# A change to a kernel

A Trainium2 kernel in raw Bass. Each change is traced through the code before it is run; then its result is given, and at the end why.

## The inputs

The reference program's inputs, by name, type and shape:

~~~text
L0_attn_x: float32 [4, 1024, 128]
L0_attn_Wz0: float32 [128, 128]
L0_attn_bz0: float32 [128]
L0_attn_Wh0: float32 [128, 128]
L0_attn_bh0: float32 [128]
L0_attn_Wz1: float32 [128, 128]
L0_attn_bz1: float32 [128]
L0_attn_Wh1: float32 [128, 128]
L0_attn_bh1: float32 [128]
L0_ffn_slot_init: float32 [64, 128]
L0_ffn_w1: float32 [256, 64]
L0_ffn_b1: float32 [64]
L0_ffn_w2: float32 [64, 64]
L0_ffn_b2: float32 [64]
L0_ffn_tau: float32 [1]
L0_ffn_Wih: float32 [384, 128]
L0_ffn_Whh: float32 [384, 128]
L0_ffn_bih: float32 [384]
L0_ffn_bhh: float32 [384]
L0_ffn_wq: float32 [128, 32]
L0_ffn_bq: float32 [32]
L0_ffn_wk: float32 [128, 32]
L0_ffn_bk: float32 [32]
L0_ffn_wv: float32 [128, 128]
L0_ffn_bv: float32 [128]
L0_ffn_ln_g: float32 [128]
L0_ffn_ln_b: float32 [128]
L0_ffn_wvp: float32 [128, 128]
L0_ffn_bvp: float32 [128]
L0_ffn_wo: float32 [128, 128]
L0_ffn_bo: float32 [128]
L1_attn_Wq: float32 [128, 128]
L1_attn_bq: float32 [128]
L1_attn_Wk: float32 [128, 128]
L1_attn_bk: float32 [128]
L1_attn_Wv: float32 [128, 128]
L1_attn_bv: float32 [128]
L1_attn_Wo: float32 [128, 128]
L1_attn_bo: float32 [128]
L1_attn_sample_idx: int32 [35]
L1_ffn_gate_w: float32 [2, 128]
L1_ffn_w1: float32 [2, 128, 512]
L1_ffn_b1: float32 [2, 512]
L1_ffn_w2: float32 [2, 512, 128]
L1_ffn_b2: float32 [2, 128]
L1_ffn_sw1: float32 [128, 512]
L1_ffn_sb1: float32 [512]
L1_ffn_sw2: float32 [512, 128]
L1_ffn_sb2: float32 [128]
L2_attn_Wq: float32 [128, 1024]
L2_attn_bq: float32 [1024]
L2_attn_Wk: float32 [128, 1024]
L2_attn_bk: float32 [1024]
L2_attn_Wv: float32 [128, 1024]
L2_attn_bv: float32 [1024]
L2_attn_Wo: float32 [1024, 128]
L2_attn_bo: float32 [128]
L2_ffn_router_w: float32 [8, 128]
L2_ffn_w13: float32 [8, 128, 512]
L2_ffn_w2: float32 [8, 256, 128]
L3_attn_norm_w: float32 [128]
L3_attn_skip_w: float32 [256, 128]
L3_attn_in_w: float32 [256, 128]
L3_attn_conv_w: float32 [256, 1, 4]
L3_attn_conv_b: float32 [256]
L3_attn_wd1: float32 [64, 256]
L3_attn_wd2: float32 [256, 64]
L3_attn_wd2_b: float32 [256]
L3_attn_wb: float32 [16, 256]
L3_attn_wc: float32 [16, 256]
L3_attn_A_log: float32 [256, 16]
L3_attn_W_D: float32 [256]
L3_attn_out_w: float32 [128, 256]
L3_ffn_Wr: float32 [128, 8]
L3_ffn_br: float32 [8]
L3_ffn_W1: float32 [8, 128, 512]
L3_ffn_b1: float32 [8, 512]
L3_ffn_W2: float32 [8, 512, 128]
L3_ffn_b2: float32 [8, 128]
~~~

## The kernel

This version passes the check below. Parts that the changes do not touch are left out, as marked.

~~~python
import numpy as np
import concourse.bass as bass
from concourse import mybir
from contextlib import ExitStack
F32 = mybir.dt.float32
FR = mybir.dt.float32r
I32 = mybir.dt.int32
ALU = mybir.AluOpType
ACT = mybir.ActivationFunctionType
AX = mybir.AxisListType.X
FILL = -3.0e38
NB, L, D = 4, 1024, 128
T = NB * L
NT = T // 128
CH = 512
NCH = T // CH
# ... lines 17 to 40 left out
    off, at, spans = 0, {}, []
# ... lines 42 to 51 left out
            off = keep
    return at, spans, off
class Semaphores:
    def __init__(self, make):
        self.make, self.idle, self.lent = make, [], []
    def __call__(self, name):
        s = self.idle.pop(0) if self.idle else [self.make(name), 0]
        self.lent.append(s)
        return s
    def keep(self):
        self.lent = []
    def end_stage(self):
        self.idle += self.lent
        self.lent = []
class Sig:
    def __init__(self, lent, keys):
        self.sem, first = lent
        self.keys, self.n = list(keys), 0
        self.place = {k: first + j + 1 for j, k in enumerate(self.keys)}
        assert len(self.place) == len(self.keys), "an event twice"
        lent[1] += len(self.keys)
    def __call__(self, key):
        assert self.keys[self.n] == key, (self.keys[self.n], key)
        self.n += 1
        return self.sem, 1
    def at(self, key):
        return self.sem, self.place[key]
class Eng:
    def __init__(self, eng):
        self.eng, self.passed = eng, {}
    def wait_ge(self, sem, n):
        if n > self.passed.get(id(sem), 0):
            self.eng.wait_ge(sem, n)
            self.passed[id(sem)] = n
class Arena:
    def __init__(self, mem, memr, size, at=0):
        self.mem, self.memr, self.size, self.o = mem, memr, size, at
    def __call__(self, cols, rows=128, dt=F32):
        assert self.o + cols <= self.size, ("arena", self.o + cols, self.size)
        v = (self.memr if dt == FR else self.mem)[0:rows, self.o:self.o + cols]
        self.o += cols
        return v.bitcast(dt) if dt == I32 else v
def g3(ap, n):
    return ap.rearrange("p (n k) -> p n k", n=n)
def spread(ap, k):
    return ap.unsqueeze(2).to_broadcast([ap.shape[0], ap.shape[1], k])
def ch(ap, i, k=CH):
    return ap[:, i * k:(i + 1) * k]
def tile(ap, i):
    return ap[:, i * 128:(i + 1) * 128]
def turns(takers, n):
    takers = list(takers)
    return {t: (j % n, takers[j - n] if j >= n else None) for j, t in enumerate(takers)}
def picked(plan, *steps):
    return [(s, a) for s, a in plan if s in steps]
def of(plan, step):
    return [a for s, a in plan if s == step]
def build(nc, wp, xT_d, sidx_d, cs_d, bkv_d, out_d):
    at, spans, WN = place()
    ctx = ExitStack()
    lone = lambda n: ctx.enter_context(nc.semaphore(n))
    sem = Semaphores(lone)
    s_w = [lone(f"s_w{i}") for i in range(len(GROUPS))]
# ... lines 115 to 120 stand in the diff
    mem = {}
    for name, n in (("W", WN), ("XT", T), ("XK", T), ("SM", SMN), ("TMP", TN)):
        mem[name] = nc.alloc_sbuf_tensor_at(name, [128, n], F32, offset=base)
        if name in ("W", "XK", "TMP"):
            mem[name + "r"] = nc.alloc_sbuf_tensor_at(name + "r", [128, n], FR, offset=base)
        base += (4 * n + 63) // 64 * 64
    W = mem["W"]
    XT, XK, SM = mem["XT"][:, :], mem["XK"][:, :], mem["SM"][:, :]
    PSALL = nc.alloc_psum_tensor("ps", [128, 4096], F32)[:, :]
    PS = [PSALL[:, i * 512:(i + 1) * 512] for i in range(8)]
    def w(name):
        r, o, c = at[name]
        return W[0:r, o:o + c]
    arena = lambda: Arena(mem["TMP"], mem["TMPr"], TN)
    arena_xk = lambda: Arena(mem["XK"], mem["XKr"], T)
    arena_w = lambda o, end: Arena(mem["W"], mem["Wr"], end, o)
    def mm(out, lhsT, rhs, start=True, stop=True, **k):
        return nc.tensor.matmul(out, lhsT, rhs, start=start, stop=stop, **k)
    def mm3(out, a, b, start=True, stop=True):
        mm(out, a[0], b[0], start, False)
        mm(out, a[0], b[1], False, False)
        return mm(out, a[1], b[0], False, stop)
    turn = lambda out, x, ident: nc.tensor.transpose(out, x, ident)
    def act(out, x, f, bias=0.0, scale=1.0, acc=None):
        if acc is None:
            return nc.scalar.activation(out, x, f, bias=bias, scale=scale)
        return nc.scalar.activation(out, x, f, bias=bias, scale=scale, accum_out=acc)
    acopy = lambda o, a: nc.scalar.copy(o, a)
    copy = lambda o, a: nc.vector.tensor_copy(o, a)
    tt = lambda o, a, b, op: nc.vector.tensor_tensor(o, a, b, op)
    ts = lambda o, a, s1, s2, op0, op1=None: (nc.vector.tensor_scalar(o, a, s1, s2, op0, op1) if op1 is not None
                                             else nc.vector.tensor_scalar(o, a, s1, None, op0))
    stt = lambda o, a, s, b, op0, op1: nc.vector.scalar_tensor_tensor(out=o, in0=a, scalar=s, in1=b, op0=op0, op1=op1)
    gtt = lambda o, a, b, op: nc.gpsimd.tensor_tensor(o, a, b, op)
    minus = lambda o, a, h: tt(o, a, h.bitcast(F32), ALU.subtract)
    eps = SM[:, 479:480]
    fences = [0]
    def fence():
        fences[0] += 1
        n = fences[0]
        def pe(e):
            nc.tensor.drain().then_inc(s_fence, 1)
            e.wait_ge(s_fence, 4 * n)
        def dve(e):
            nc.vector.drain().then_inc(s_fence, 1)
            e.wait_ge(s_fence, 4 * n)
        def scalar(e):
            nc.scalar.drain().then_inc(s_fence, 1)
            e.wait_ge(s_fence, 4 * n)
        def pool(e):
            nc.gpsimd.drain().then_inc(s_fence, 1)
            e.wait_ge(s_fence, 4 * n)
        return dict(pe=pe, dve=dve, act=scalar, pool=pool, n=n)
    XP = 4096 + 256
    xh_all, xl_all = mem["TMPr"][:, XP:XP + T], mem["TMPr"][:, XP + T:XP + 2 * T]
    LN_SRC = lambda k: XK if k == 5 else XT
    LN_ROUTE = {5: ("rwT", 3), 7: ("Wr", 6)}
    ln_plans = {}
    for k in range(1, 9):
        p = ln_plans[k] = [("centre", (k, 0)), ("centre", (k, 1))]
        for i in range(NCH):
            if i + 2 < NCH:
                p.append(("centre", (k, i + 2)))
# ... lines 184 to 206 left out
    def layernorm(k):
        ar = arena()
        junk = [ar(512) for _ in range(2)]
        ss, rs, sd = SM[:, 0:32], SM[:, 32:64], SM[:, 480:512]
        src, plan = LN_SRC(k), ln_plans[k]
# ... lines 212 to 238 left out
        def scalar(e):
            e.wait_ge(s_eps, 1)
            for step, (_, i) in plan:
                if step == "norm":
                    e.wait_ge(*ln_cen.at((k, i)))
                    for j in range(4):
                        c = 4 * i + j
                        r = act(tile(junk[i % 2], j), tile(pc[i % 4], j), ACT.Square, scale=128 ** -0.5, acc=ss[:, c:c + 1])
# ... lines 247 to 249 left out
                elif step == "back" and routed:
                    e.wait_ge(*ln_tr.at((k, i)))
                    acopy(ch(XT, i), pt[i % 3]).then_inc(*ln_xa((k, i)))
# ... lines 253 to 268 left out
        def sync(e):
            if last:
                for i in range(NCH):
                    e.wait_ge(*ln_xk.at((k, i)))
                    nc.sync.dma_start(out_d.rearrange("b (n p) d -> p (b n) d", p=128)[:, 4 * i:4 * i + 4, :],
                                      g3(ch(XK, i), 4)).then_inc(s_out, 16)
        return dict(pe=pe, dve=dve, act=scalar, sync=sync)
    def stage1():
        ar = arena()
# ... lines 278 to 293 left out
        before = lambda p, n: seq[p - n]
# ... lines 295 to 307 left out
        def scalar(e):
            e.wait_ge(s_w[0], 16)
            e.wait_ge(*bias.at("bh5"))
            for p, (l, i) in enumerate(seq):
# ... lines 312 to 315 left out
                act(Ba[p % 3], pz, ACT.Sigmoid, bias=nb[:, l:l + 1], scale=-1.0)
                act(Bz[p % 3], pz, ACT.Sigmoid, bias=b[:, 2 * l:2 * l + 1])
                act(Bs[p % 3], ph, ACT.Sigmoid, bias=b[:, 2 * l + 1:2 * l + 2]).then_inc(*sg((l, i)))
        def dve(e):
# ... lines 320 to 324 left out
            for p, (l, i) in enumerate(seq):
# ... lines 326 to 335 left out
                if l == 0:
                    h = ch(H1, i)
                    first = H1[:, i * 512 - 1:i * 512] if i % 2 else 0.5
                else:
                    h = Bh[i % 3]
                    first = Bh[(i - 1) % 3][:, 511:512] if i % 2 else 0.5
                    if i >= 3:
                        e.wait_ge(*added.at(i - 3))
                nc.vector.tensor_tensor_scan(h, a, g, first, ALU.mult, ALU.add).then_inc(*hs((l, i)))
        def pool(e):
            for i in range(NCH):
                e.wait_ge(*hs.at((1, i)))
                gtt(ch(XT, i), ch(XT, i), Bh[i % 3], ALU.add).then_inc(*added(i))
        return dict(pe=pe, dve=dve, act=scalar, pool=pool)
    def stage2():
        ar = arena()
# ... lines 352 to 366 left out
        s4 = slotT.unsqueeze(1).to_broadcast([128, 4, 64])
# ... lines 368 to 478 left out
        def scalar(e):
# ... lines 480 to 483 left out
            for i in range(NCH):
                e.wait_ge(*sub.at(i))
                act(c4(E, i), c4(E, i), ACT.Exp).then_inc(*ex(i))
            def alpha_rows(i):
                e.wait_ge(*trn.at(i))
                acopy(ch(aT, i), tbank(i)[0:64, :]).then_inc(*trc(i))
# ... lines 490 to 498 left out
            act(sc, sc, ACT.Exp, scale=32 ** -0.5).then_inc(*A("sexp"))
# ... lines 500 to 502 left out
            for b in range(NB):
                r = act(tile(jk, b), tile(PS[1][0:64, :], b), ACT.Square, scale=128 ** -0.5, acc=ss[:, b:b + 1])
# ... lines 505 to 509 left out
        def dve(e):
# ... lines 511 to 530 left out
            for i in range(NCH + 1):
                if i < NCH:
                    q, lg, r_ = q4(i), c4(Lg, i), c4(R, i)
                    e.wait_ge(*lgp.at(i))
                    tt(g3(lg, 4), g3(pl[i % 2], 4), w("b2r").unsqueeze(1).to_broadcast([128, 4, 64]), ALU.add).then_inc(*lga(i))
# ... lines 536 to 543 left out
                    tt(E3[:, q, :], Lg3[:, q, :], v8[:, q, 0:1].to_broadcast([128, 4, 64]), ALU.subtract).then_inc(*sub(i))
# ... lines 545 to 576 left out
            tt(g3(vK, 4), g3(PS[1][0:64, :], 4), w("bvr").unsqueeze(1).to_broadcast([64, 4, 128]), ALU.add).then_inc(*V("v"))
# ... lines 578 to 606 left out
        def pool(e):
            for i in range(NCH):
                e.wait_ge(*ex.at(i))
                e.wait_ge(*neq.at(i))
                gtt(c4(E, i), c4(E, i), c4(R, i), ALU.mult).then_inc(*kept(i))
        return dict(pe=pe, dve=dve, act=scalar, pool=pool)
    def stage3():
        ar = arena()
# ... lines 615 to 628 left out
        ar.o = mark
# ... lines 630 to 696 left out
        plan_b1, plan_b2, plan = [], [], []
        kv0 = keys_values(0)
        for _ in range(4):
# ... lines 700 to 711 left out
        for u in range(5 * NB):
            b, j = divmod(u, 5)
# ... lines 714 to 757 left out
        bank = lambda s, a: PS[5 + bank3[s, a][0]]
# ... lines 759 to 762 left out
        def measure_pe(e):
# ... lines 764 to 771 left out
            for step, a in plan_a:
# ... lines 773 to 776 left out
                elif step == "measure":
# ... lines 778 to 781 left out
                    if p >= 2:
                        e.wait_ge(*m_out.at(divmod(p - 2, 4)))
# ... lines 784 to 791 left out
        def side_pe(e, step, a):
# ... lines 793 to 798 left out
            elif step == "vmean":
# ... lines 800 to 804 left out
                mm(p[0:112, 128:256], xmean(a).to_broadcast([128, 112]), w("aWv"), True, False)
# ... lines 806 to 845 left out
        def unit_pe(e, step, u):
            b, j = divmod(u, 5)
# ... lines 848 to 891 left out
        def side_act(e, step, a):
            if step == "xk":
                if a:
                    e.wait_ge(*k_low.at((a - 1, 1)))
                act(KTb, ch(XT, a, L), ACT.Copy, scale=1.0 / 1024, acc=xmean(a))
                if a:
                    e.wait_ge(*ga_pe.at((a - 1, 1, 7)))
                acopy(XKs[0], ch(XK, a, L)).then_inc(*xk_act(a))
            elif step == "key":
# ... lines 901 to 908 left out
                acopy(ch(kt[0], i), ch(KTb, i)).then_inc(*k_high(a))
            elif step == "gathered":
# ... lines 911 to 915 left out
                acopy(Xs[:, u0 * 16:u1 * 16], bank("gather", a)[:, 0:(u1 - u0) * 16]).then_inc(*gx_act(a))
            elif step == "pos":
# ... lines 918 to 921 left out
                acopy(posB[i], bank(step, a)[0:112, :]).then_inc(*ps_act(a))
# ... lines 923 to 929 left out
        def unit_act(e, step, u):
            if step == "score":
                e.wait_ge(*sc_neg.at(u))
                act(PR, PSALL[0:112, 0:1024], ACT.Exp, bias=smax(u, 1), scale=8 ** -0.5, acc=smax(u, 2)).then_inc(*sc_exp(u))
            elif step == "ptile":
# ... lines 935 to 937 left out
                acopy(PTt[:, 0:448], PS[2][:, 0:448]).then_inc(*pt_act(u))
# ... lines 939 to 954 left out
        def side_dve(e, step, a):
# ... lines 956 to 962 left out
            elif step == "value":
# ... lines 964 to 967 left out
                tt(g3(ch(VKs[b % 2], i), 4), g3(bank(step, a), 4), w("abvr").unsqueeze(1).to_broadcast([128, 4, 128]), ALU.add).then_inc(*v_dve(a))
            elif step == "hot":
# ... lines 970 to 976 left out
                tt(hotb[k][:, 0:n].rearrange("p (u h) -> p u h", h=16), PK4[:, c, b, :].unsqueeze(1).to_broadcast([128, u1 - u0, 16]),
                   w("iotau")[:, o:o + n].rearrange("p (u h) -> p u h", h=16), ALU.is_equal).then_inc(*hot(a))
            elif step == "qproj":
# ... lines 980 to 984 left out
                stt(qb.rearrange("p (u h) -> p u h", h=16), bank(step, a)[:, 0:n].rearrange("p (u h) -> p u h", h=16),
                    w("abq"), hm.unsqueeze(1).to_broadcast([128, u1 - u0, 16]), ALU.add, ALU.mult).then_inc(*qp_sum(a))
# ... lines 987 to 1004 left out
        def unit_dve(e, step, u):
            b, j = divmod(u, 5)
# ... lines 1007 to 1035 left out
        def dve(e):
# ... lines 1037 to 1040 left out
            tt(g3(SO, 8), sif.unsqueeze(1).to_broadcast([128, 8, 35]), spread(w("tokid"), 35), ALU.is_equal).then_inc(*V("so"))
# ... lines 1042 to 1049 left out
            for step, a in plan_a:
                if step == "keys":
                    e.wait_ge(*V.at("ksum"))
                    tt(kv2(a)[:, :, 0:280].rearrange("p g (h s) -> p g h s", h=8),
                       ks[:, a * 35:(a + 1) * 35].unsqueeze(1).unsqueeze(1).to_broadcast([128, 2, 8, 35]),
                       hm2.unsqueeze(3).to_broadcast([128, 2, 8, 35]), ALU.mult)
                    ts(kv2(a)[:, :, 280:288], hm2, ksum[:, a:a + 1], None, ALU.mult).then_inc(*kbank(a))
                elif step == "measure":
                    n, j = a
                    b, i = divmod(n, 2)
# ... lines 1060 to 1092 left out
        def side_pool(e, step, a):
            if step == "xk":
                e.wait_ge(*xk_act.at(a))
                gtt(XKs[1], ch(XK, a, L), XKs[0].bitcast(F32), ALU.subtract).then_inc(*xk_low(a))
            elif step == "key":
# ... lines 1098 to 1100 left out
                gtt(ch(kt[1], i), ch(KTb, i), ch(kt[0], i).bitcast(F32), ALU.subtract).then_inc(*k_low(a))
        def pool(e):
            nc.gpsimd.dma_start(sidx, sidx_d.partition_broadcast(128)).then_inc(s_idx, 16)
# ... lines 1104 to 1109 left out
        return dict(pe=pe, dve=dve, act=scalar, pool=pool)
    def stage4():
        ar, ax = arena(), arena_xk()
# ... lines 1113 to 1123 left out
        plan, second, pend = [("x", 0), ("choose", 0)], [], []
# ... lines 1125 to 1187 left out
        def scalar(e):
            e.wait_ge(s_w[2], 16)
            for step, a in plan:
# ... lines 1191 to 1195 left out
                elif step == "parts" and odd(a):
# ... lines 1197 to 1199 left out
                    acopy(hb[nth[a] % 6][0], rb[nth[a] % 4]).then_inc(*c_act(a))
# ... lines 1201 to 1257 left out
        def pool(e):
            for step, a in plan:
                if step == "choose":
# ... lines 1261 to 1265 left out
                    gtt(l1x, xl.bitcast(F32), mask, ALU.mult).then_inc(*l1(a))
                    e.wait_ge(*l1.at(a))
                    gtt(l0x, xl.bitcast(F32), l1x.bitcast(F32), ALU.subtract).then_inc(*l0(a))
                elif step == "parts" and third(a):
                    h, l = hb[nth[a] % 6]
                    e.wait_ge(*high(a))
                    gtt(l, rb[nth[a] % 4], h.bitcast(F32), ALU.subtract).then_inc(*s_pool(a))
        return dict(pe=pe, dve=dve, act=scalar, pool=pool)
    def stage5():
        ar = arena()
# ... lines 1276 to 1292 left out
        dm = w("dmask").unsqueeze(1).unsqueeze(1).to_broadcast([128, 2, 2, 128])
# ... lines 1294 to 1316 left out
        plan = [("weights", 0), ("x", (0, 0)), ("x", (0, 1))]
# ... lines 1318 to 1353 left out
        S = range(NS)
# ... lines 1355 to 1364 left out
        bank = lambda s, a: PS[bank2[s, a][0]]
# ... lines 1366 to 1381 left out
        def pe(e):
            for step, a in plan:
# ... lines 1384 to 1404 left out
                elif step == "score":
                    m, c = divmod(a, 4)
# ... lines 1407 to 1416 left out
                elif step == "state":
                    m, c = divmod(a, 4)
# ... lines 1419 to 1427 left out
                elif step == "out":
                    m, c = divmod(a, 4)
# ... lines 1430 to 1461 left out
        def scalar(e):
            e.wait_ge(s_w[3], 16)
            for step, a in plan:
# ... lines 1465 to 1479 left out
                elif step == "value":
# ... lines 1481 to 1484 left out
                    act(k5(Ke)[:, c, :, 0, :], kk, ACT.Copy, scale=co[:, n:n + 1])
                    act(k5(Ke)[:, c, :, 1, :], kk, ACT.Copy, scale=co[:, 8 + n:9 + n]).then_inc(*v_act(a))
                elif step == "state":
# ... lines 1488 to 1491 left out
                    acopy(Sb[k], Sp[:, 0:260]).then_inc(*s_act(a))
                elif step == "oturn":
# ... lines 1494 to 1497 left out
                    acopy(ch(OT[0], h), PS[7]).then_inc(*t_act(a))
        def dve(e):
# ... lines 1500 to 1503 left out
            for step, a in plan:
# ... lines 1505 to 1542 left out
                elif step == "out":
                    m, c = divmod(a, 4)
# ... lines 1545 to 1573 left out
        def pool(e):
            e.wait_ge(s_cs, 16)
            for step, a in plan:
                if step == "query":
# ... lines 1578 to 1582 left out
                    gtt(ch(Qe, h), ch(Qr, h), ch(CS, i), ALU.mult).then_inc(*q_pool(a))
        def sync(e):
            e.wait_ge(s_fence, 4 * begun)
            nc.sync.dma_start(CS, cs_d).then_inc(s_cs, 16)
            nc.sync.dma_start(bvr, bkv_d[1:2, :].partition_broadcast(128)).then_inc(s_bv, 16)
        begun = fences[0]
        return dict(pe=pe, dve=dve, act=scalar, pool=pool, sync=sync)
    MOE = {6: dict(nu=4, nd=2, ahead=3, g=4), 8: dict(nu=4, nd=4, ahead=4, g=6)}
    def moe_plan(k):
        nd, ahead = MOE[k]["nd"], MOE[k]["ahead"]
        plan, second, pend, seen = [("row", (k, 0))], [], [], set()
# ... lines 1594 to 1621 left out
    ROUTE = {6: "logits max shifted sum reciprocal probs top pair pair_reciprocal first_fill first replaced taken kept scaled",
# ... lines 1623 to 1643 left out
    rows = of(moe_all, "row")
    mw_pe, mw_act, mw_dve = (Sig(sem("moe_row_" + n), rows) for n in ("pe", "high", "low"))
    sem.keep()
    def route_stage(k):
        nu, nd, g = MOE[k]["nu"], MOE[k]["nd"], MOE[k]["g"]
        ar, ax = arena(), arena_xk()
        lg, V8, pr, R, rp, cum = ax(256), ax(256), ax(NT * 16), ax(NT * 16), ax(256), ax(256)
# ... lines 1651 to 1656 left out
        m, s, s2 = SM[:, 96:128], SM[:, 128:160], SM[:, 160:192]
        l3, p3, v3, c3 = g3(lg, NT), g3(pr, NT)[:, :, 0:8], g3(V8, NT), g3(cum, NT)
# ... lines 1659 to 1672 left out
        def dve(e):
# ... lines 1674 to 1676 left out
            nc.vector.memset(pr, FILL).then_inc(*mr_dve((k, "prfill")))
# ... lines 1678 to 1680 left out
            else:
                tt(l3, g3(PS[7][:, 0:256], NT), w("brr").unsqueeze(1).to_broadcast([128, NT, 8]), ALU.add).then_inc(*mr_dve((k, "logits")))
# ... lines 1683 to 1693 left out
            for c in range(NT):
                r = nc.vector.max(V8[:, c * 8:c * 8 + 8], pr[:, c * 16:c * 16 + 8])
            r.then_inc(*mr_dve((k, "top")))
            e.wait_ge(*at_("top"))
            if k == 6:
                stt(s2, v3[:, :, 0], 1e-6, v3[:, :, 1], ALU.add, ALU.add).then_inc(*mr_dve((k, "pair")))
                e.wait_ge(*at_("pair"))
                nc.vector.reciprocal(s2, s2).then_inc(*mr_dve((k, "pair_reciprocal")))
                nc.vector.memset(rp, FILL).then_inc(*mr_dve((k, "first_fill")))
                e.wait_ge(*at_("first_fill"))
                copy(g3(rp, NT)[:, :, 0:2], v3[:, :, 0:2]).then_inc(*mr_dve((k, "first")))
                e.wait_ge(*at_("first"))
# ... lines 1706 to 1721 left out
            for c in range(NT):
                r = nc.vector.match_replace(R[:, c * 16:c * 16 + 16], rp[:, c * 8:c * 8 + 8], pr[:, c * 16:c * 16 + 16], FILL)
# ... lines 1724 to 1728 left out
            if k == 6:
                e.wait_ge(*at_("kept"))
                tt(w3, w3, spread(s2, 8), ALU.mult).then_inc(*mr_dve((k, "scaled")))
        def scalar(e):
            e.wait_ge(*at_("shifted"))
            act(lg, lg, ACT.Exp).then_inc(*mr_act(k))
        def pool(e):
            nc.gpsimd.memset(WT.bitcast(F32), 0.0).then_inc(*mr_zero(k))
        memory = dict(ar=ar, WT=WT, WK=WK, wb=wb, s8=s8, weights=weights, routed=(k, ROUTE[k].split()[-1]))
        return dict(dve=dve, act=scalar, pool=pool), memory
    def expert_stage(k, M):
        nu, nd, ahead = MOE[k]["nu"], MOE[k]["nd"], MOE[k]["ahead"]
        ar, ax = M["ar"], arena_xk()
# ... lines 1742 to 1752 left out
        plan = moe_plans[k]
# ... lines 1754 to 1766 left out
        def pe(e):
            for step, a in plan:
# ... lines 1769 to 1776 left out
                elif step == "gate":
# ... lines 1778 to 1781 left out
                    mm(PS[0], s8[:, x:x + 1].to_broadcast([40, 128]), ch(WT, i)[0:40, :]).then_inc(*mg_pe(a))
# ... lines 1783 to 1807 left out
        def scalar(e):
            for step, a in plan:
                if step == "row":
                    e.wait_ge(*mw_pe.at(a))
                    e.wait_ge(*mr_zero.at(k))
                    acopy(ch(WT, a[1])[0:8, :], PS[0][0:8, :]).then_inc(*mw_act(a))
                elif step == "gate":
# ... lines 1815 to 1817 left out
                    acopy(gb[gth[a] % 2], PS[0]).then_inc(*mg_act(a))
# ... lines 1819 to 1829 left out
                elif step == "parts" and (k == 6 or odd(a)):
# ... lines 1831 to 1833 left out
                    acopy(hb[nth[a] % NH][0], fb[nth[a] % 3] if k == 6 else rb[nth[a] % 4]).then_inc(*mo_hact(a))
# ... lines 1835 to 1876 left out
        def pool(e):
            for step, a in plan:
                if step == "parts" and odd(a):
                    h, l = hb[nth[a] % NH]
                    e.wait_ge(*high(a))
                    gtt(l, fb[nth[a] % 3] if k == 6 else rb[nth[a] % 4], h.bitcast(F32), ALU.subtract).then_inc(*mo_lpool(a))
                elif step == "down" and a[3] == nd - 1:
                    _, x, i, c = a
                    g, y = (k, x, i), ch(XT, i)
                    e.wait_ge(*mg_out.at(g))
                    if x:
                        e.wait_ge(*mg_add.at((k, x - 1, i)))
                    gtt(y, y, vb[gth[g] % 2], ALU.add).then_inc(*mg_add(g))
        return dict(pe=pe, dve=dve, act=scalar, pool=pool)
    def stage6():
        route, M = route_stage(6)
        return [route, expert_stage(6, M)]
    def norm_stage():
        ss, rs, sd, negA = SM[:, 0:32], SM[:, 32:64], SM[:, 212:244], SM[:, 244:276]
        ar = arena()
        junk = [ar(512) for _ in range(2)]
        q4 = lambda ap, i: ap[:, 4 * i:4 * i + 4]
        rms_sq, rms_sd, rms_rs, rms_x, rms_tr, rms_xt = (
            Sig(sem("s7_rms_" + n), range(NCH)) for n in ("squares", "deviation", "reciprocal", "normed", "turned", "rows"))
        aexp = Sig(sem("s7_decay_exp"), ("A",))
        def pe(e):
            for i in range(NCH):
                e.wait_ge(*rms_x.at(i))
                if i >= 2:
                    e.wait_ge(*rms_xt.at(i - 2))
                for j in range(4):
                    r = turn(tile(PS[i % 2], j), tile(XK, 4 * i + j), w("ident"))
                r.then_inc(*rms_tr(i))
        def scalar(e):
            e.wait_ge(s_w[5], 16)
            act(negA, w("Alog"), ACT.Exp).then_inc(*aexp("A"))
            for i in range(NCH):
                for j in range(4):
                    c = 4 * i + j
                    r = act(tile(junk[i % 2], j), tile(XK, c), ACT.Square, scale=128 ** -0.5, acc=ss[:, c:c + 1])
                r.then_inc(*rms_sq(i))
                e.wait_ge(*rms_sq.at(i))
                act(q4(sd, i), q4(ss, i), ACT.Sqrt, bias=eps).then_inc(*rms_sd(i))
        def dve(e):
            e.wait_ge(*aexp.at("A"))
            ts(negA, negA, -1.0, None, ALU.mult)
            def rows(i):
                e.wait_ge(*rms_tr.at(i))
                ts(ch(XK, i), PS[i % 2], w("normw"), None, ALU.mult).then_inc(*rms_xt(i))
            for i in range(NCH):
                x = ch(XK, i)
                e.wait_ge(*rms_sd.at(i))
                nc.vector.reciprocal(q4(rs, i), q4(sd, i)).then_inc(*rms_rs(i))
                e.wait_ge(*rms_rs.at(i))
                tt(g3(x, 4), g3(x, 4), spread(q4(rs, i), 128), ALU.mult).then_inc(*rms_x(i))
                if i:
                    rows(i - 1)
            rows(NCH - 1)
        return dict(pe=pe, dve=dve, act=scalar)
    def scan_stage():
        negA, car, carx = SM[:, 244:276], SM[:, 276:308], SM[:, 308:314]
        ar = arena()
        sets = [tuple(ar(1024) for _ in range(4)) for _ in range(2)]
# ... lines 1940 to 1949 stand in the diff
        def prepare(i):
            yield [("open", (i, 0))]
            yield [("gate", (i, 0))]
            yield [("last", (i, 0)), ("open", (i, 1))]
            yield [("shut", (i, 0)), ("gate", (i, 1))]
            yield [("last", (i, 1))]
            yield [("shut", (i, 1)), ("rank", i)]
            yield [("rank_out", i), ("bc", i)]
            yield [("delta", (i, 0)), ("bc_out", i)]
            yield [("softplus", (i, 0)), ("delta", (i, 1))]
            yield [("softplus", (i, 1))]
            yield [("explog", i)]
            yield [("dx", i)]
        plan = [x for y in prepare(0) for x in y]
        nxt = None
        for g in range(-2, GN + 1):
            if g + 2 < GN:
                plan.append(("head", g + 2))
            if 0 <= g + 1 < GN:
                plan.append(("decay", g + 1))
            if 0 <= g < GN:
                plan.append(("body", g))
            if 16 <= g and g % 16 == 1 or g == GN + 1:
                plan.append(("result", g // 16 - 1))
            if 0 <= g - 1 < GN:
                plan.append(("tail", g - 1))
                if (g - 1) % 16 == 15:
                    plan.append(("output", (g - 1) // 16))
            if g >= 0 and g % 16 == 1 and g // 16 + 1 < NCH:
                nxt = prepare(g // 16 + 1)
            if nxt is not None and g % 16 != 0:
                plan += next(nxt, [])
        plan.append(("result", NCH - 1))
        oe = of(plan, "open")
        const = Sig(sem("s7_constants"), ("conv", "zero", "bias", "select"))
        sk_pe, sk_act, in_pe, in_act, cx_act, cv_act = (
            Sig(sem("s7_" + n), oe) for n in ("skip_pe", "skip_tanh", "in_pe", "in_rows", "in_carried", "conv_first"))
        xe_act = Sig(sem("s7_in_start"), oe)
        gt_dve, t1_dve, t2_dve = (Sig(sem("s7_" + n), of(plan, "gate")) for n in ("skip_gate", "conv_1", "conv_2"))
        t3_dve, xt_act = (Sig(sem("s7_" + n), of(plan, "last")) for n in ("conv_3", "x_tanh"))
        xs_dve = Sig(sem("s7_x"), of(plan, "shut"))
        I = range(NCH)
        rk_pe, rk_dve, bc_pe, bh_dve, bc_dve, ex_act, ln_act, dl_dve, dx_pool, out_pe, res_dve = (
            Sig(sem("s7_" + n), I) for n in ("rank_pe", "rank", "bc_pe", "bc_high", "bc", "delta_exp", "delta_log", "delta", "dx", "out_pe", "out"))
        de_pe, mx_dve, ab_act = (Sig(sem("s7_delta_" + n), of(plan, "delta")) for n in ("pe", "max", "abs"))
# ... lines 1995 to 2001 stand in the diff
        for s, a in plan:
            if s == "open":
                takers += [("skip", a), ("in", a)]
            elif s in ("rank", "bc", "delta", "output"):
                takers.append((s, a))
        before = turns(takers, 1)
        let_go = {"skip": gt_dve, "in": in_act, "rank": rk_dve, "bc": bc_dve, "delta": ab_act, "output": res_dve}
        bank = lambda s, a: pr
        def bank_free(e, s, a):
            last = before[s, a][1]
            if last is not None:
                e.wait_ge(*let_go[last[0]].at(last[1]))
        def set_free(e, i):
            if i >= 2:
                e.wait_ge(*out_pe.at(i - 2))
        def pe(e):
            e.wait_ge(s_w[5], 16)
            for step, a in plan:
                if step == "open":
                    i, x = a
                    bank_free(e, "skip", a)
                    mm(bank("skip", a), tile(skT, x), ch(XK, i)).then_inc(*sk_pe(a))
                    bank_free(e, "in", a)
                    mm(bank("in", a), tile(inT, x), ch(XK, i)).then_inc(*in_pe(a))
                elif step == "rank":
                    bank_free(e, step, a)
                    e.wait_ge(*xs_dve.at((a, 1)))
                    for x in range(2):
                        r = mm(bank(step, a)[0:64, :], w("wd1T")[:, x * 64:(x + 1) * 64], ch(sets[a % 2][1], x), x == 0, x == 1)
                    r.then_inc(*rk_pe(a))
                elif step == "bc":
                    bank_free(e, step, a)
                    for x in range(2):
                        r = mm(bank(step, a)[0:32, :], w("wbcT")[:, x * 32:(x + 1) * 32], ch(sets[a % 2][1], x), x == 0, x == 1)
                    r.then_inc(*bc_pe(a))
                elif step == "delta":
                    i, x = a
# ... lines 2039 to 2056 stand in the diff
                elif step == "tail":
                    i, n = divmod(a, 16)
                    for x in range(2):
                        e.wait_ge(*hc_dve.at((a, x)))
                        if n == 0 and i:
                            e.wait_ge(*z_dve.at((i - 1, 1)))
                        mm(Yp[x], w("ident"), Cb[(2 * a + x) % 4], n == 0, n == 15).then_inc(*y_pe((a, x)))
                elif step == "output":
                    bank_free(e, step, a)
                    e.wait_ge(*zg_dve.at((a, 1)))
                    for x in range(2):
                        r = mm(bank(step, a), tile(w("outT"), x), ch(sets[a % 2][2], x), x == 0, x == 1)
                    r.then_inc(*out_pe(a))
        def carry(e, g, x):
            if g >= 0 and g // 16 % 2 == 0:
                j = x * 16 + g % 16
                e.wait_ge(*h_dve.at((g, x)))
                acopy(car[:, j:j + 1], Hb[(2 * g + x) % 4][:, 511:512]).then_inc(*c_act((g, x)))
        def scalar(e):
            e.wait_ge(s_w[5], 16)
            e.wait_ge(*const.at("bias"))
            for step, a in plan:
                if step == "open":
                    i, x = a
                    sk = ch(sets[i % 2][0], x)
                    cx = carx[:, 3 * x:3 * x + 3]
                    e.wait_ge(*sk_pe.at(a))
                    set_free(e, i)
                    act(sk, bank("skip", a), ACT.Tanh, scale=0.5).then_inc(*sk_act(a))
                    if i:
                        e.wait_ge(*t3_dve.at((i - 1, x)))
                        e.wait_ge(*cx_act.at((i - 1, x)))
                    acopy(xe[x][:, 0:3], zero if i % 2 == 0 else cx).then_inc(*xe_act(a))
                    e.wait_ge(*in_pe.at(a))
                    acopy(xe[x][:, 3:515], bank("in", a)).then_inc(*in_act(a))
                    e.wait_ge(*in_act.at(a))
                    acopy(cx, xe[x][:, 512:515]).then_inc(*cx_act(a))
                    if i:
                        e.wait_ge(*dl_dve.at(i - 1))
                    act(ch(ev, x), xe[x][:, 0:512], ACT.Identity, scale=cw[:, 4 * x:4 * x + 1], bias=cb[:, x:x + 1]).then_inc(*cv_act(a))
                elif step == "last":
                    i, x = a
                    e.wait_ge(*t3_dve.at(a))
                    act(ch(sets[i % 2][1], x), ch(ev, x), ACT.Tanh).then_inc(*xt_act(a))
                elif step == "softplus":
                    i, x = a
                    e.wait_ge(*mx_dve.at(a))
                    e.wait_ge(*xs_dve.at((i, x)))
                    act(ch(ev, x), bank("delta", a), ACT.Abs, bias=w("wd2b")[:, x:x + 1]).then_inc(*ab_act(a))
                elif step == "explog":
                    e.wait_ge(*ab_act.at((a, 1)))
# ... lines 2108 to 2118 stand in the diff
                    for x in range(2):
# ... lines 2120 to 2128 stand in the diff
            ts(cb, w("convb"), 0.5, None, ALU.mult).then_inc(*const("bias"))
            copy(s2, w("ss2")).then_inc(*const("select"))
            def tap(a, j):
                i, x = a
                v = ch(ev, x)
                return stt(v, xe[x][:, j:j + 512], cw[:, 4 * x + j:4 * x + j + 1], v, ALU.mult, ALU.add)
            for step, a in plan:
                if step == "gate":
                    i, x = a
                    sk = ch(sets[i % 2][0], x)
                    e.wait_ge(*sk_act.at(a))
                    stt(sk, sk, 1.0, bank("skip", a), ALU.add, ALU.mult).then_inc(*gt_dve(a))
                    e.wait_ge(*cv_act.at(a))
                    tap(a, 1).then_inc(*t1_dve(a))
                    e.wait_ge(*t1_dve.at(a))
                    tap(a, 2).then_inc(*t2_dve(a))
                elif step == "last":
                    e.wait_ge(*t2_dve.at(a))
                    tap(a, 3).then_inc(*t3_dve(a))
                elif step == "shut":
                    i, x = a
                    xs = ch(sets[i % 2][1], x)
                    e.wait_ge(*xt_act.at(a))
                    stt(xs, xs, 1.0, ch(ev, x), ALU.add, ALU.mult).then_inc(*xs_dve(a))
                elif step == "rank_out":
                    e.wait_ge(*rk_pe.at(a))
                    if a:
                        e.wait_ge(*de_pe.at((a - 1, 1)))
                    copy(d1, bank("rank", a)[0:64, :]).then_inc(*rk_dve(a))
                elif step == "bc_out":
                    BC, p = BCs[a % 2], bank("bc", a)
                    e.wait_ge(*bc_pe.at(a))
# ... lines 2161 to 2166 stand in the diff
                    e.wait_ge(*de_pe.at(a))
                    set_free(e, i)
                    ts(ch(sets[i % 2][2], x), bank("delta", a), w("wd2b")[:, x:x + 1], 0.0, ALU.add, ALU.max).then_inc(*mx_dve(a))
                elif step == "dx":
                    dl = sets[a % 2][2]
                    e.wait_ge(*ln_act.at(a))
                    e.wait_ge(*mx_dve.at((a, 1)))
                    tt(dl, dl, ev, ALU.add).then_inc(*dl_dve(a))
                elif step == "body":
                    i, n = divmod(a, 16)
                    for x in range(2):
                        q, j = 2 * a + x, x * 16 + n
                        first = 0.0 if i % 2 == 0 else car[:, j:j + 1]
                        e.wait_ge(*a_act.at((a, x)))
                        e.wait_ge(*u_pool.at((a, x)))
                        if a >= 2 and (a - 2) // 16 % 2 == 0:
                            e.wait_ge(*c_act.at((a - 2, x)))
                        if i % 2:
# ... lines 2185 to 2191 stand in the diff
                        e.wait_ge(*c_pe.at(a))
                        if a >= 2:
                            e.wait_ge(*y_pe.at((a - 2, x)))
                        tt(Cb[q % 4], pC[a % 2], Hb[q % 4], ALU.mult).then_inc(*hc_dve((a, x)))
                elif step == "output":
                    sk, xs, dl, dx = sets[a % 2]
                    for x in range(2):
                        z = ch(dl, x)
                        e.wait_ge(*y_pe.at((16 * a + 15, x)))
                        e.wait_ge(*a_act.at((16 * a + 15, 1)))
                        e.wait_ge(*dx_pool.at(a))
                        stt(z, ch(xs, x), w("WD")[:, x:x + 1], Yp[x], ALU.mult, ALU.add).then_inc(*z_dve((a, x)))
                        e.wait_ge(*z_dve.at((a, x)))
                        stt(z, z, 0.5, ch(sk, x), ALU.mult, ALU.mult).then_inc(*zg_dve((a, x)))
                elif step == "result":
                    x = ch(XT, a)
                    e.wait_ge(*out_pe.at(a))
                    stt(x, x, 2.0, bank("output", a), ALU.mult, ALU.add).then_inc(*res_dve(a))
        def pool(e):
            for step, a in plan:
                if step == "dx":
                    sk, xs, dl, dx = sets[a % 2]
                    e.wait_ge(*dl_dve.at(a))
                    gtt(dx, dl, xs, ALU.mult).then_inc(*dx_pool(a))
# ... lines 2216 to 2229 stand in the diff
        route, M = route_stage(8)
        return [route, expert_stage(8, M)]
    src, o = {}, 0
    for g, (a, b) in enumerate(spans):
        src[g] = o
        o += b - a
    weights = lambda g: nc.sync.dma_start(W[:, spans[g][0]:spans[g][1]], wp[:, src[g]:src[g] + spans[g][1] - spans[g][0]])
    def late_weights(n):
        def sync(e):
            e.wait_ge(s_fence, 4 * n)
            for g in (1, 2, 3):
                e.wait_ge(s_w[g], 16)
            weights(LATE).then_inc(s_w[LATE], 16)
        return sync
    stages = [stage1, stage2, stage3, stage4, stage5, stage6, stage7, stage8]
    parts = []
    for k in range(1, LAST + 1):
        s = stages[k - 1]()
        for part in (s if isinstance(s, list) else [s]):
            parts += [part, fence()]
        sem.end_stage()
        if k == 5:
            parts.append(dict(sync=late_weights(parts[-1]["n"])))
        parts += [layernorm(k), fence()]
    block = ctx.enter_context(nc.Block())
    @block.tensor
    def _(engine):
        e = Eng(engine)
        for part in parts:
            if "pe" in part:
                part["pe"](e)
    @block.vector
    def _(engine):
        e = Eng(engine)
        for part in parts:
            if "dve" in part:
                part["dve"](e)
    @block.scalar
    def _(engine):
        e = Eng(engine)
        for part in parts:
            if "act" in part:
                part["act"](e)
    @block.gpsimd
    def _(engine):
        e = Eng(engine)
        for part in parts:
            if "pool" in part:
                part["pool"](e)
    @block.sync
    def _(engine):
        e = Eng(engine)
        weights(0).then_inc(s_w[0], 16)
        for b in range(NB):
            nc.sync.dma_start(ch(XT, b, L), xT_d[:, b * L:(b + 1) * L]).then_inc(s_x[b], 16)
        for g in ORDER[1:]:
            weights(g).then_inc(s_w[g], 16)
        for part in parts:
            if "sync" in part:
                part["sync"](e)
        e.wait_ge(s_out, 16 * NCH)
    ctx.close()
# ... lines 2292 to 2319 left out
def kernel(**inputs):
    from concourse import bacc as _bacc
    from concourse.bass_utils import run_bass_kernel_spmd as _run
    I = {k: np.asarray(v) for k, v in inputs.items()}
    c, cs = constants()
    P = dict(c)
# ... lines 2326 to 2328 left out
    for l in range(2):
        P[f"Wz{l}"], P[f"Wh{l}"] = I[f"L0_attn_Wz{l}"].T, I[f"L0_attn_Wh{l}"].T
    P["b_l0a"] = np.stack([I["L0_attn_" + n] for n in ("bz0", "bh0", "bz1", "bh1")], 1)
    f = lambda n: I["L0_ffn_" + n]
# ... lines 2333 to 2340 left out
    f = lambda n: I["L1_attn_" + n]
# ... lines 2342 to 2344 left out
    f = lambda n: I["L1_ffn_" + n]
# ... lines 2346 to 2349 left out
    f = lambda n: I["L2_attn_" + n]
# ... lines 2351 to 2353 left out
    P["rwT"] = I["L2_ffn_router_w"].T
    P["w13"] = I["L2_ffn_w13"].transpose(1, 0, 2).reshape(128, -1)
    P["w2e"] = ck(I["L2_ffn_w2"].reshape(2048, 128))
    f = lambda n: I["L3_attn_" + n]
# ... lines 2358 to 2362 left out
    f = lambda n: I["L3_ffn_" + n]
# ... lines 2364 to 2374 left out
    x = I["L0_attn_x"]
    arrays = {
        "wp": np.ascontiguousarray(np.concatenate(cols, 1)),
        "xT": np.ascontiguousarray(x.reshape(T, D).T),
        "sidx": np.ascontiguousarray(I["L1_attn_sample_idx"].reshape(1, 35)),
        "cs": cs,
        "bkv": np.ascontiguousarray(np.stack([I["L2_attn_bk"], I["L2_attn_bv"]], 0)),
# ... lines 2382 to 2384 left out
    for k, a in arrays.items():
        h[k] = nc.dram_tensor(k, a.shape, mybir.dt.from_np(a.dtype), kind="ExternalInput").ap()
    out = nc.dram_tensor("out", (NB, L, D), F32, kind="ExternalOutput").ap()
# ... lines 2388 to 2390 left out
~~~

## The check

Each version is built for the chip and then run in the instruction-level simulator with its race detector on. The run must end, and the outputs must be finite and agree with the reference within bounds. A version can fail by a data race, a semaphore race, a deadlock, NaN or inf, wrong values, a read of memory that it has not written, or a refusal by the build. The simulator fills memory that was never written with NaN and refuses most reads of bytes that still belong to an earlier tile.

## Change 1, to the kernel above

~~~diff
--- before.py
+++ after.py
@@ -115,6 +115,8 @@
     s_x = [lone(f"s_x{b}") for b in range(NB)]
     s_idx, s_cs, s_bv, s_out = (lone(n) for n in ("s_idx", "s_cs", "s_bv", "s_out"))
     s_fence, s_eps = lone("s_fence"), lone("s_eps")
+    s_row, s_row_in = [lone(f"s_row{j}") for j in range(2)], [lone(f"s_row_in{j}") for j in range(4)]
+    rows_d = nc.dram_tensor("rows", (NCH, 16, CH), F32).ap()
     base = (nc.sbuf_base + 63) // 64 * 64
     SMN = 512
     TN = (nc.sbuf_usable_end - base) // 4 - WN - 2 * T - SMN - 64
@@ -1940,10 +1942,11 @@
         ev = ar(1024)
         xe = [ar(515), ar(515)]
         d1 = ar(512, 64)
-        Bb, Ub, Hb, Cb = ([ar(512) for _ in range(n)] for n in (3, 6, 4, 4))
-        pB, pC, Ab, Yp, pr = PS[0], PS[1:3], PS[3:5], PS[5:7], PS[7]
+        Bb, Ub, Hb, Cb = ([ar(512) for _ in range(n)] for n in (4, 6, 4, 4))
+        pC, Ab, Yp, pr = PS[1:3], (PS[0], PS[3], PS[4]), PS[5:7], PS[7]
         skT, inT, cw, cb = w("skT"), w("inT"), SM[:, 320:328], SM[:, 328:330]
         zero = SM[:, 330:333]
+        Bw = [ar(512, 16), ar(512, 16)]
         BCs = [ar(512, 64, FR), ar(512, 64, FR)]
         s2 = ar(32, 64, FR)
         GN = NCH * 16
@@ -1995,7 +1998,7 @@
         z_dve, zg_dve = (Sig(sem("s7_y_" + n), [(i, e) for i in I for e in range(2)]) for n in ("skip", "gated"))
         G = range(GN)
         GE = [(g, e) for g in G for e in range(2)]
-        b_pe, c_pe, b_act = (Sig(sem("s7_" + n), G) for n in ("b_pe", "c_pe", "b_rows"))
+        c_pe, raw_act = Sig(sem("s7_c_pe"), G), Sig(sem("s7_b_rows"), I)
         a_act, u_pool, h_dve, hc_dve, y_pe = (Sig(sem("s7_" + n), GE) for n in ("decay", "input", "state", "read", "y_sum"))
         c_act = Sig(sem("s7_carried"), [(g, e) for g, e in GE if g // 16 % 2 == 0])
         takers = []
@@ -2039,18 +2042,11 @@
                     bank_free(e, step, a)
                     e.wait_ge(*rk_dve.at(i))
                     mm(bank(step, a), tile(w("wd2T"), x), d1).then_inc(*de_pe(a))
-                elif step == "head":
+                elif step == "decay":
                     i, n = divmod(a, 16)
                     BC = BCs[i % 2]
                     e.wait_ge(*bc_dve.at(i))
                     e.wait_ge(*const.at("select"))
-                    if a:
-                        e.wait_ge(*b_act.at(a - 1))
-                    mm(pB, s2[:, n:n + 1].to_broadcast([64, 128]), BC).then_inc(*b_pe(a))
-                elif step == "decay":
-                    i, n = divmod(a, 16)
-                    BC = BCs[i % 2]
-                    e.wait_ge(*bc_dve.at(i))
                     if a >= 2:
                         e.wait_ge(*hc_dve.at((a - 2, 1)))
                     mm(pC[a % 2], s2[:, 16 + n:17 + n].to_broadcast([64, 128]), BC).then_inc(*c_pe(a))
@@ -2108,11 +2104,11 @@
                     act(ev, ev, ACT.Exp, scale=-1.0).then_inc(*ex_act(a))
                     e.wait_ge(*ex_act.at(a))
                     act(ev, ev, ACT.Ln, bias=1.0).then_inc(*ln_act(a))
-                elif step == "head":
-                    e.wait_ge(*b_pe.at(a))
-                    if a >= 3:
-                        e.wait_ge(*u_pool.at((a - 3, 1)))
-                    acopy(Bb[a % 3], pB).then_inc(*b_act(a))
+                elif step == "bc_out":
+                    e.wait_ge(*bc_pe.at(a))
+                    if a >= 2:
+                        e.wait_ge(s_row[a % 2], 16 * (a // 2))
+                    acopy(Bw[a % 2], bank("bc", a)[0:16, :]).then_inc(*raw_act(a))
                 elif step == "decay":
                     i, n = divmod(a, 16)
                     dl = sets[i % 2][2]
@@ -2120,9 +2116,9 @@
                         carry(e, a - 1, x)
                         q = 2 * a + x
                         e.wait_ge(*dl_dve.at(i))
-                        if q >= 2:
-                            e.wait_ge(*h_dve.at(GE[q - 2]))
-                        act(Ab[x], ch(dl, x), ACT.Exp, scale=negA[:, x * 16 + n:x * 16 + n + 1]).then_inc(*a_act((a, x)))
+                        if q >= 3:
+                            e.wait_ge(*h_dve.at(GE[q - 3]))
+                        act(Ab[q % 3], ch(dl, x), ACT.Exp, scale=negA[:, x * 16 + n:x * 16 + n + 1]).then_inc(*a_act((a, x)))
         def dve(e):
             ts(cw, w("convw"), 0.5, None, ALU.mult).then_inc(*const("conv"))
             nc.vector.memset(zero, 0.0).then_inc(*const("zero"))
@@ -2161,6 +2157,7 @@
                     set_free(e, a)
                     copy(BC[0:32, :], p[0:32, :]).then_inc(*bh_dve(a))
                     e.wait_ge(*bh_dve.at(a))
+                    e.wait_ge(*raw_act.at(a))
                     minus(BC[32:64, :], p[0:32, :], BC[0:32, :]).then_inc(*bc_dve(a))
                 elif step == "softplus":
                     i, x = a
@@ -2185,7 +2182,7 @@
                             e.wait_ge(*c_act.at((a - 16, x)))
                         if a >= 2:
                             e.wait_ge(*hc_dve.at((a - 2, x)))
-                        nc.vector.tensor_tensor_scan(Hb[q % 4], Ab[x], Ub[q % 6], first, ALU.mult, ALU.add).then_inc(*h_dve((a, x)))
+                        nc.vector.tensor_tensor_scan(Hb[q % 4], Ab[q % 3], Ub[q % 6], first, ALU.mult, ALU.add).then_inc(*h_dve((a, x)))
                     for x in range(2):
                         q = 2 * a + x
                         e.wait_ge(*h_dve.at((a, x)))
@@ -2216,14 +2213,25 @@
                 elif step == "head":
                     i, n = divmod(a, 16)
                     dx = sets[i % 2][3]
-                    e.wait_ge(*b_act.at(a))
+                    e.wait_ge(s_row_in[a % 4], 16 * (a // 4 + 1))
                     e.wait_ge(*dx_pool.at(i))
                     for x in range(2):
                         q = 2 * a + x
                         if q >= 6:
                             e.wait_ge(*h_dve.at(GE[q - 6]))
-                        gtt(Ub[q % 6], ch(dx, x), Bb[a % 3], ALU.mult).then_inc(*u_pool((a, x)))
-        return dict(pe=pe, dve=dve, act=scalar, pool=pool)
+                        gtt(Ub[q % 6], ch(dx, x), Bb[a % 4], ALU.mult).then_inc(*u_pool((a, x)))
+        def sync(e):
+            for step, a in plan:
+                if step == "bc_out":
+                    e.wait_ge(*raw_act.at(a))
+                    nc.sync.dma_start(rows_d[a], Bw[a % 2]).then_inc(s_row[a % 2], 16)
+                elif step == "head":
+                    i, n = divmod(a, 16)
+                    e.wait_ge(s_row[i % 2], 16 * (i // 2 + 1))
+                    if a >= 4:
+                        e.wait_ge(*u_pool.at((a - 4, 1)))
+                    nc.sync.dma_start(Bb[a % 4], rows_d[i, n:n + 1, :].partition_broadcast(128)).then_inc(s_row_in[a % 4], 16)
+        return dict(pe=pe, dve=dve, act=scalar, pool=pool, sync=sync)
     def stage7():
         return [norm_stage(), scan_stage()]
     def stage8():
~~~

### Trace

1. The diff, hunk by hunk.
 - Setup adds s_row0..1, s_row_in0..3 and the DRAM tensor rows_d (NCH, 16, CH) = (8, 16, 512).
 - The scan arena gives Bb 4 slots instead of 3 and adds Bw, two [16, 512] tiles. Ab becomes (PS[0], PS[3], PS[4]) and pB goes.
 - Signals: b_pe and b_act go; raw_act over range(8) arrives.
 - PE: the "head" matmul goes, and its wait on "select" moves to "decay".
 - ACT: "head" goes. "bc_out" copies bank PS[7] rows 0:16 to Bw. "decay" uses Ab[q % 3] and waits for h_dve q-3.
 - DVE: a raw_act wait before `minus`; the scan reads Ab[q % 3].
 - Pool: waits on s_row_in and reads Bb[a % 4].
 - Sync: a new program stores rows and loads broadcasts.

2. Ab ring. For q=0,1,2 ACT writes PS[0], PS[3], PS[4] with no q-3 wait. At q=3 it waits for `h_dve.at(GE[0])` and then writes PS[0], which scan 0 has read. At q=101 it waits for scan 98, and both use slot 2. At q=255 it waits for 252, slot 0. The scan reads `Ab[q % 3]` after `a_act.at((a, x))`. Does PS[0] have another owner? pC is PS[1:3], Yp is PS[5:7], pr is PS[7], and norm_stage's PS[0] lies behind a fence. While ACT writes slot q, DVE can only be in q-1 or q-2, which are other banks. The ring holds.

3. Could the q-3 wait make a cycle with carry? In decay(g+1), ACT runs `carry(e, a - 1, x)`, which waits for h_dve((g, x)). That scan needs a_act(g, x), already issued, c_act(g-2, x) from decay(g-1), and u_pool(g, x). None depends on decay(g+1), and the new wait for scan 2g or 2g-1 asks no more than this one in even chunks. No cycle there.

4. Bw and rows_d. ACT at a=0,1 writes Bw[0], Bw[1]. At a=2 it waits for s_row[0] >= 16, so store 0 has landed; at a=7 for s_row[1] >= 48, after stores 1, 3 and 5. Sync waits for raw_act(a) before each store. The load for chunk i waits for `s_row[i % 2], 16 * (i // 2 + 1)`: chunk 0 for 16, chunk 3 for 32, chunk 7 for 64. Each rows_d[i] is written once, so DRAM has no reuse hazard. The Trainium skill's DMA page says ordering between dependent DMAs comes from the full completion count, which this wait takes. Two stores on one s_row are never in flight together, because raw_act(i+2) follows ACT's wait for store i.

5. Bb. Loads 0..3 fill slots 0..3. Load 4 waits for u_pool((0, 1)), the last read of Bb[0]; load 64 for (60, 1); load 127 for (123, 1). Pool waits for s_row_in[0] >= 16 at a=0, >= 272 at a=64, and s_row_in[3] >= 512 at a=127. Since u_pool(a-4) follows Pool's wait on load a-4, one semaphore never counts two loads in flight. That closes partial DMA counts too.

6. Sync is outside the fences. Can it touch TMP early, or wait on a semaphore that a later stage increments? Its first wait is raw_act(0), which ACT gives only after the fence that follows norm_stage, so earlier TMP users are done. At the end, load 127 comes after all of sync's waits and Pool needs it before reaching its fence. Stores are finished before their loads issue. Recycled semaphores and TMP are therefore safe on both sides.

7. Deadlock around bc_out. PE issues bc(i), then delta(i, 0) waits for bc_dve(i) through bank_free. DVE's `minus` waits for raw_act(i), and ACT's copy needs only bc_pe(i) and an old store. ACT's earlier decay steps need DVE body steps that stand before bc_out in the plan. For chunk 1, prepare starts at g=1 and ends at g=12; head 16 stands at g=14, so sync meets bc_out(1) before it. For chunk 0 everything precedes head 0. The chain has no cycle.

8. Removed waits. PE's "head" held the select wait, now in decay. `bc_dve` is still waited for there. BC reuse is guarded by `set_free` on out_pe(a-2), after all c_pe of that chunk. ACT's lost wait on u_pool(a-3) protected Bb alone: Ub is guarded by h_dve q-6, dx is rewritten only after Pool's wait for `dl_dve`, which DVE gives after the body steps that waited for that set's u_pool, and xs is guarded through out_pe, itself after dx_pool and z.

9. Values. `s2[:, n]` picked B row n and `16 + n` picks C, matching Bw as rows 0:16. The select table's contents are left out. The raw fp32 row replaces a sum of high and low parts, which is closer to the source. rows_d[i, n:n+1, :] is [1, 512], broadcast to [128, 512] as sidx_d and bkv_d are. ACT may read PSUM and write SBUF; both DMAs touch SBUF and DRAM only.

10. PS[7] in bc_out has two readers. ACT runs `acopy(Bw[a % 2], bank("bc", a)[0:16, :])` after bc_pe; DVE runs `copy(BC[0:32, :], p[0:32, :])` after bc_pe and set_free. Does anything order them? The new raw_act wait stands after the DVE copy, before `minus`. So ACT's read and the first DVE read can overlap in one bank and quadrant, while `minus` is ordered. The Trainium skill's PSUM page says such a pair collides on silicon even when both read. As a memory dependence it is read against read, with no bytes changed; whether the detector reports it is not settled by the printed lines. This stays open.

11. Release of PS[7]: let_go["bc"] is bc_dve, after raw_act, so the next PE write into the bank follows both readers.

12. Space and counts. The arena grows by 512 + 1024 = 1536 columns to 8192+1024+1030+512+9216+1024+1024+32 = 22054. TN depends on WN, whose groups are left out, so the limit cannot be formed. Six semaphores are added outright and stage 7 borrows one fewer; the total against the limit cannot be formed either.

13. Forecast. Writes, reuse, DMA counts and the wait graph close. The riskiest new access is ACT's read of PS[7] beside DVE's first copy. Its release to PE is closed by `e.wait_ge(*raw_act.at(a))` before `minus`, but the overlap of the two reads is not ordered. If the detector counts read pairs in a bank, the first failure is B; otherwise the version should pass. Since neither access writes the bank, a pass is somewhat likelier.

Verdict before the run: it passes the check (chance of passing: 60 in 100).

### Result

The version failed with a data race.

~~~text
PsumBankConflict: PSUM bank conflict (core 0): Activation READ(ps) and the earlier DVE READ(ps) both use PSUM bank 7, partitions 0-31, and nothing orders them: the earlier instruction is DVE instruction #2467 and engine Activation is only synchronized with DVE instructions through #2466.
Prior Instruction I-17167 : DVE TensorCopy wait:S[s3_q_high]>=73 out=[dt.float32r@TMPr_56_set+20998:[[24868, 32], [1, 512]]] in=[dt.float32@ps_set+3584:[[4096, 32], [1, 512]]]  update:S[s3_q_low]++1
Current Instruction I-24129 : ACT TensorCopy wait:S[s3_q_high]>=73 out=[dt.float32@TMP_55_set+19974:[[24868, 16], [1, 512]]] in=[dt.float32@ps_set+3584:[[4096, 16], [1, 512]]]  update:S[s3_ptile_dve]++1
~~~

## Trying a fix

Step 10 found this: DVE #2467 is `copy(BC[0:32, :], p[0:32, :])`, ACT I-24129 the `Bw` copy. Offsets 20998 and 19974 are BCs[0] and Bw[0], chunk 0, in PS[7]. ACT must wait for `bh_dve`; `minus` already waits for `raw_act`.

~~~diff
--- before.py
+++ after.py
@@ -2109,4 +2109,5 @@
                     if a >= 2:
                         e.wait_ge(s_row[a % 2], 16 * (a // 2))
+                    e.wait_ge(*bh_dve.at(a))
                     acopy(Bw[a % 2], bank("bc", a)[0:16, :]).then_inc(*raw_act(a))
                 elif step == "decay":
~~~

The three reads of PS[7] become a chain: DVE copy, ACT copy, `minus`. ACT now also depends on `set_free`, but out_pe(a-2) belongs to a step that stands before bc_out(a), and no earlier DVE body needs this ACT copy, so no cycle appears. No tile or semaphore is added, and the arena's 22054 columns fit the 24868 in the message. A fault in the new DMA paths could still be hidden. Chance of passing: 88 in 100.

The patched version passed the check.

The run confirms that the added wait clears the conflict and no second fault shows; the patched version was not run on a chip. It cures the fault and keeps the whole change, giving up the overlap of the two copies and leaving ACT's `bc_pe` wait redundant.

## Why change 1 failed

The rule that decides the case is that two engines may not overlap in one PSUM bank and quadrant, reads against reads included; the checker's report applies it, and the Trainium skill's PSUM page states it. Before the change DVE alone read the bc result, so its own waits were enough. A chip would be exposed too: that page measured ScalarE-read with VectorE-read collisions as error 1004 with mostly wrong data.

The trace in hindsight. Step 10 found the exact pair and quoted the page's rule, then set it aside with "read against read, with no bytes changed" and left it open. Step 13 then put a pass ahead. It was assumed, unchecked, that the detector might treat bank conflicts like ordinary memory dependences. The result reports the PSUM bank conflict as a data race.

The printed passing code also showed the rule at work. In "softplus" ACT waits for `mx_dve.at(a)` before its Abs reads `bank("delta", a)`, although Abs uses nothing that DVE's max wrote. That wait keeps the two readers of the bank apart; "bc_out" had no such wait until the patched version added one.

Step 3's list of what the scan needs leaves out `hc_dve.at((a - 2, x))` and, in odd chunks, `c_act.at((a - 16, x))`. Both come from earlier plan steps, so its conclusion stands. The counts in steps 2, 4, 5 and 12 recount correctly. The patched version passed, so no second fault was hidden behind the first in this check.

To carry over. When a change lets a second engine access a PSUM bank and quadrant, check that one engine's access is ordered after the other's completion, directly or through other waits, and not just that both follow the matmul: two reads of one bank and quadrant by different engines conflict as well.
